# Host-side relayout of x1, x2 and wvT with the matching loads, tile shape and views, plus a longer TensorE warm-up

A Trainium2 kernel in Tile, reviewed for correctness before it was run.

## The reference

~~~python
import numpy as np
import jax
import jax.numpy as jnp
def _softmax(x, axis=-1):
    return jax.nn.softmax(x, axis=axis)
def _gelu(x):
    return jax.nn.gelu(x, approximate=True)
def _silu(x):
    return jax.nn.silu(x)
def _sigmoid(x):
    return jax.nn.sigmoid(x)
def _layernorm(x, axis=-1, eps=1e-05):
    m = jnp.mean(x, axis=axis, keepdims=True)
    v = jnp.var(x, axis=axis, keepdims=True)
    return (x - m) / jnp.sqrt(v + eps)
def _scatter_add(tgt, idx, src, axis=0):
    return tgt.at[idx].add(src)
def _segment_sum(src, seg, n):
    return jax.ops.segment_sum(src, seg, n)
kernel_name = 'mk_xattn_seq_d1_seqx_r2_d3dc25'
def setup_inputs(seed: int=0):
    np.random.seed(seed)
    _w = jnp.asarray
    def _rec_inputs():
        import jax
        import jax.numpy as jnp
        _rk = jax.random.key(seed)
        x = -0.0003929 + 0.9999 * jax.random.normal(jax.random.fold_in(_rk, 1), (8, 512, 1024), jnp.float32)
        _lenS = 512 - jax.random.randint(jax.random.fold_in(_rk, 7), (8,), 0, max(1, 512 // 4) + 1, jnp.int32)
        _lenS2 = 512 - jax.random.randint(jax.random.fold_in(_rk, 8), (8,), 0, max(1, 512 // 4) + 1, jnp.int32)
        _ctx_2048P = jax.random.normal(jax.random.fold_in(_rk, 11), (8, 16, 1024), jnp.float32)
        _ctx_2048c = jax.random.dirichlet(jax.random.fold_in(_rk, 511), 0.3 * jnp.ones((16,), jnp.float32), (8, 512))
        _ctx_2048t = jnp.einsum('bsk,bkd->bsd', _ctx_2048c, _ctx_2048P)
        _ctx_2048t = _ctx_2048t * jax.lax.rsqrt(jnp.mean(jnp.square(_ctx_2048t)) + 1e-12) * 0.953939
        ctx_2048 = 2.81802e-05 + 1.00001 * (_ctx_2048t + 0.3 * jax.random.normal(jax.random.fold_in(_rk, 611), (8, 512, 1024), jnp.float32))
        return (x, ctx_2048)
    x, ctx_2048 = _rec_inputs()
    def _L0_xattn_setup():
        import jax, jax.numpy as jnp
        import numpy as np
        B, C1, C2, N = (8, 512, 512, 1024)
        D = C2 // 8
        key = jax.random.key(seed)
        ks = jax.random.split(key, 8)
        s1 = 1.0 / np.sqrt(C1)
        s2 = 1.0 / np.sqrt(C2)
        return {'x1': jax.random.normal(ks[0], (B, C1, N), jnp.float32), 'x2': jax.random.normal(ks[1], (B, C2, N), jnp.float32), 'Wq': jax.random.uniform(ks[2], (D, C1), jnp.float32, -s1, s1), 'bq': jax.random.uniform(ks[3], (D,), jnp.float32, -s1, s1), 'Wk': jax.random.uniform(ks[4], (D, C2), jnp.float32, -s2, s2), 'bk': jax.random.uniform(ks[5], (D,), jnp.float32, -s2, s2), 'Wv': jax.random.uniform(ks[6], (C1, C2), jnp.float32, -s2, s2), 'bv': jax.random.uniform(ks[7], (C1,), jnp.float32, -s2, s2)}
    _L0_xattn_all = _L0_xattn_setup()
    _L0_xattn_in = {k: v for k, v in _L0_xattn_all.items() if k in ('Wq', 'bq', 'Wk', 'bk', 'Wv', 'bv')}
    del _L0_xattn_all
    return {'x': x, 'ctx_2048': ctx_2048, 'L0_xattn_Wq': _L0_xattn_in['Wq'], 'L0_xattn_bq': _L0_xattn_in['bq'], 'L0_xattn_Wk': _L0_xattn_in['Wk'], 'L0_xattn_bk': _L0_xattn_in['bk'], 'L0_xattn_Wv': _L0_xattn_in['Wv'], 'L0_xattn_bv': _L0_xattn_in['bv']}
def reference(x, ctx_2048, L0_xattn_Wq, L0_xattn_bq, L0_xattn_Wk, L0_xattn_bk, L0_xattn_Wv, L0_xattn_bv):
    import jax
    import jax.numpy as jnp
    def _L0_xattn_ref(x1, x2, Wq, bq, Wk, bk, Wv, bv):
        import jax, jax.numpy as jnp
        import numpy as np
        B, C1, C2, N = (8, 512, 512, 1024)
        D = C2 // 8
        q = jnp.einsum('bcn,dc->bnd', x1, Wq) + bq
        k = jnp.einsum('bcn,dc->bdn', x2, Wk) + bk[:, None]
        v = jnp.einsum('bcn,dc->bdn', x2, Wv) + bv[:, None]
        attn = jax.nn.softmax(jnp.einsum('bnd,bdm->bnm', q, k), axis=2)
        attn_out = jnp.einsum('bcm,bnm->bcn', v, attn)
        return attn_out + x1
    x = _L0_xattn_ref(x, ctx_2048, L0_xattn_Wq, L0_xattn_bq, L0_xattn_Wk, L0_xattn_bk, L0_xattn_Wv, L0_xattn_bv)
    return x
_drawn_inputs = setup_inputs
def setup_inputs(seed=0):
    import zlib
    import numpy as np
    out = dict(_drawn_inputs(seed))
    spreads = {}
    factors = {'L0_xattn_bq': 2.746, 'L0_xattn_bk': 8.0}
    for name, (base, spread) in spreads.items():
        noise = np.random.default_rng([zlib.crc32(name.encode()), seed]).standard_normal(out[name].shape)
        drawn = base * np.exp(spread * noise) if base else spread * noise
        out[name] = jnp.asarray(drawn.astype(out[name].dtype))
    for name, factor in factors.items():
        out[name] = (out[name] * factor).astype(out[name].dtype)
    return out
~~~

## The kernel before

This version passed the check below.

~~~python
from contextlib import ExitStack
import concourse.bass as bass
import concourse.tile as tile
from concourse import mybir
from concourse.bass import ts
from concourse.bass_isa import ReduceOp
from concourse._compat import with_exitstack
F32 = mybir.dt.float32
FR = mybir.dt.float32r
AF = mybir.ActivationFunctionType
ALU = mybir.AluOpType
T = 4096.0
SPLIT = 1.0 - 2.0**-13
FIRST = """
wh.0 VF.0.0 VF.1.0 wl.0 VF.0.1 VF.1.1 wd.0 w4.0 lwq wh.1 VF.0.2 VF.1.2 wl.1 VF.0.3 VF.1.3 wd.1 w4.1 ldx2.0
VF.2.0 VF.2.1 ldx2.1 lsd K xh.2 xh.3 bv ke xl.2 xl.3 jf.0 xd.2 xd.3 sy.4 sy.5 jf.1 vh.0 vl.0 vd.0 ldx1.0
VF.2.2 VF.2.3 jf.2 ldx1.1 Q kc qe kr qd kl VF.3.0 VF.3.1 VF.3.2 VF.3.3 jf.3 vh.1 vl.1 vd.1 VY.5 cy.5 VY.4 cy.4
VX.4 VX.5 +ldx1.1 qr ql S.0.0 S.0.1 S.0.2 S.0.5 S.0.7 Sc.0.0 Sc.0.1 Sc.0.2 jn.4 jn.5 vh.2 vl.2 vd.2 S.0.3
Sc.0.3 S.0.4 Sc.0.4 Sc.0.5 S.0.6 Sc.0.6 Sc.0.7 VX.7 sy.7 sy.6 +ldx1.0 +Q +qe VY.7 cy.7 VY.6 cy.6 S.1.0 Sc.1.0
S.1.4 S.1.1 Sc.1.1 S.1.3 S.1.5 F.0 T.0 L.0 L.1 E.0 E.1 es.0 F.1 VX.6 jn.6 jn.7 vh.3 vl.3 vd.3 +ldx2.0 S.1.2
Sc.1.2 Sc.1.3 Sc.1.4 Sc.1.5 RF.0.0 RF.0.1 RF.0.2 T.1 L.3 E.3 L.2 RF.0.3 RF.0.4 S.1.7 a1.0 a2.0 a3.0 tot.0
RF.0.5 S.1.6 Sc.1.6 Sc.1.7 F.2 +qd +qr +ql E.2 H.2 es.1 l.2 a1.1 d.2 RF.1.0 H.3 l.3 d.3 +ldx2.1 +K +ke +kc
RF.1.1 RF.1.2 RF.0.6 RF.0.7 RF.1.3 RF.1.4 RF.1.5 RF.1.6 RF.1.7 R.2.0 R.2.1 T.2 L.4 L.5 E.4 H.4 R.2.2 few.0
rec.0 r2.0 of.0 of.1 oa.0 oa.1 st.0 st.1 R.2.3 R.2.4 R.2.5 R.2.6 R.2.7 a2.1 a3.1 R.3.0 F.3 R.3.1 +kr +kl
+S.0.0 +S.0.2 R.3.2 l.4 d.4 T.3 L.6 L.7 E.5 H.5 es.2 l.5 a1.2 d.5 R.3.3 +Sc.0.0 R.3.4 +S.0.1 +Sc.0.1 +Sc.0.2
R.3.5 R.3.6 E.6 H.6 l.6 d.6 R.3.7 R.4.0 +S.0.3 +Sc.0.3 +S.0.4 +Sc.0.4 R.4.1 R.4.2 tot.1 few.1 R.4.3 +S.0.5
+Sc.0.5 +S.0.6 +Sc.0.6 a2.2 a3.2 tot.2 few.2 R.4.4 R.4.5 rec.1 r2.1 oy.2 oy.3 o.2 o.3 oa.2 oa.3 st.2 st.3
R.4.6 +S.0.7 +Sc.0.7 +F.0 +xh.0 +xl.0 +xd.0 R.4.7 +S.1.1 R.5.0 R.5.1 E.7 H.7 es.3 l.7 a1.3 d.7 rec.2 r2.2 oy.4
+T.0 +L.0 +L.1 +E.0 +E.1 R.5.2 R.5.3 o.4 oa.4 st.4 R.5.4 +F.1 R.5.5 R.5.6 R.5.7 oy.5 o.5 oa.5 st.5 R.6.0 R.6.1
R.6.2 R.6.3 R.6.4 R.6.5 R.6.6 a2.3 a3.3 +S.1.0 +Sc.1.0 +Sc.1.1 R.6.7 oy.6 o.6 R.7.0 R.7.1 R.7.2 R.7.3 +xh.2
+xl.2 R.7.4 R.7.5 R.7.6 +xh.3 +xh.1 +xl.1 +xd.1 +sy.0 +T.1 +L.2 +L.3 +xd.2 R.7.7 oy.7 o.7 +S.1.3 tot.3 few.3
rec.3 +sy.1 +S.1.2 +Sc.1.2 +Sc.1.3 +es.0 +a1.0 +sy.3
"""
MIDDLE = """
VY.0 cy.0 VX.0 jn.0 sy.2 xl.3 -r2.3 -os.7 VX.1 VY.1 cy.1 jn.1 vh.0 xd.3 S.1.4 Sc.1.4 +ldx1.0 sy.5 VY.2 cy.2
VX.2 +ldx1.1 S.1.5 Sc.1.5 vl.0 vd.0 VY.3 cy.3 VX.3 jn.2 jn.3 H.1 l.1 d.1 E.3 a2.0 a3.0 S.1.6 Sc.1.6 VX.4 vh.1
vl.1 vd.1 -oa.7 -st.7 VY.5 cy.5 VX.5 sy.4 VY.4 cy.4 jn.4 jn.5 S.1.7 Sc.1.7 F.2 E.2 es.1 VX.6 H.0 l.0 d.0 tot.0
few.0 rec.0 vh.2 vl.2 vd.2 sy.7 +Q VX.7 sy.6 VY.6 cy.6 jn.6 VY.7 R.0.0 a1.1 a2.1 R.0.1 R.0.2 cy.7 jn.7 vh.3
R.0.3 +ldx2.0 T.2 L.4 E.4 R.0.4 a3.1 R.0.5 vl.3 vd.3 +ldx2.1 R.1.0 +qe +qd F.3 R.1.1 tot.1 few.1 L.5 R.1.2
-os.6 -oa.6 -st.6 R.1.3 R.1.4 R.0.6 R.0.7 R.1.5 r2.0 oy.0 o.0 oa.0 st.0 R.1.6 R.1.7 H.2 l.2 d.2 E.5 es.2 a1.2
+qr +ql H.3 l.3 d.3 H.5 +K +ke +kc R.2.0 R.2.1 R.2.2 R.2.3 R.2.4 T.3 L.6 L.7 oy.1 o.1 oa.1 st.1 R.2.5 rec.1
H.4 l.4 d.4 R.2.6 R.2.7 a2.2 R.3.0 R.3.1 R.3.2 R.3.3 R.3.4 R.3.5 R.3.6 E.6 H.6 R.3.7 E.7 a3.2 R.4.0 es.3 a1.3
R.4.1 +kr +kl +S.0.0 +S.0.2 +Sc.0.0 l.5 d.5 H.7 l.7 d.7 R.4.2 +S.0.1 +Sc.0.1 +Sc.0.2 r2.1 oy.2 oy.3 R.4.3
tot.2 few.2 rec.2 R.4.4 o.2 oa.2 st.2 a2.3 a3.3 R.4.5 r2.2 +S.0.3 +Sc.0.3 +S.0.5 R.4.6 R.4.7 oy.4 l.6 o.3
+xh.0 +xl.0 +xd.0 R.5.0 +S.0.4 +Sc.0.4 +Sc.0.5 R.5.1 R.5.2 tot.3 few.3 R.5.3 R.5.4 d.6 +S.0.7 +S.0.6 +Sc.0.6
+Sc.0.7 +F.0 +T.0 R.5.5 oa.3 st.3 R.5.6 R.5.7 oy.5 o.5 oa.5 st.5 rec.3 R.6.0 o.4 oa.4 st.4 +xh.1 +xl.1 R.6.1
+S.1.0 +Sc.1.0 R.6.2 +xh.3 +S.1.1 +Sc.1.1 +L.1 R.6.3 +F.1 R.6.4 +S.1.2 +Sc.1.2 R.6.5 R.6.6 R.6.7 +L.0 +xd.1
+xh.2 +xl.2 R.7.0 +sy.0 oy.6 o.6 R.7.1 +S.1.3 +Sc.1.3 R.7.2 +E.1 R.7.3 +T.1 +L.2 +L.3 R.7.4 +E.0 +es.0 +a1.0
R.7.5 +sy.1 R.7.6 R.7.7 oy.7 o.7 +xd.2 +sy.3
"""
LAST = """
VY.0 VX.0 H.1 cy.0 jn.0 sy.2 -r2.3 -os.7 xl.3 VX.1 VY.1 cy.1 jn.1 S.1.4 Sc.1.4 lt xd.3 H.0 l.1 vh.0 vl.0 VY.2
VX.2 l.0 cy.2 jn.2 E.3 sy.4 VY.3 cy.3 VX.3 jn.3 vd.0 sy.5 d.0 S.1.5 Sc.1.5 VY.4 VX.4 cy.4 S.1.6 -oa.7 -st.7
sy.6 vh.1 vl.1 E.2 es.1 a1.1 VY.5 cy.5 VX.5 a2.0 S.1.7 vd.1 VY.6 VX.6 jn.4 jn.5 VX.7 sy.7 VY.7 R.0.0 R.0.1
R.0.2 R.0.3 Sc.1.6 Sc.1.7 F.2 vh.2 vl.2 -os.6 -oa.6 -st.6 a3.0 a2.1 cy.6 jn.6 d.1 R.1.0 R.1.1 R.1.2 R.1.3 H.2
cy.7 jn.7 vh.3 T.2 L.4 E.4 a3.1 vd.2 R.0.4 R.1.4 R.0.5 R.1.5 l.2 tot.0 few.0 vl.3 H.4 H.3 rec.0 vd.3 R.0.6
R.1.6 R.0.7 R.1.7 L.5 tot.1 d.2 R.2.0 R.2.1 R.2.2 R.2.3 R.2.4 R.2.5 R.2.6 R.2.7 F.3 E.5 es.2 a1.2 few.1 rec.1
r2.0 oy.0 o.0 oa.0 st.0 l.3 d.3 R.3.0 R.3.1 R.3.2 R.3.3 R.3.4 R.3.5 R.3.6 R.3.7 oy.1 o.1 T.3 L.6 E.6 oa.1 st.1
L.7 E.7 es.3 a1.3 r2.1 oy.2 l.4 d.4 R.4.0 R.4.1 R.4.2 R.4.3 R.4.4 R.4.5 R.4.6 R.4.7 a2.2 a3.2 tot.2 few.2 o.2
oa.2 st.2 H.5 l.5 d.5 R.5.0 R.5.1 R.5.2 R.5.3 R.5.4 R.5.5 R.5.6 R.5.7 oy.3 o.3 oa.3 H.6 l.6 a2.3 a3.3 tot.3
few.3 rec.2 d.6 R.6.0 R.6.1 R.6.2 R.6.3 R.6.4 R.6.5 R.6.6 R.6.7 r2.2 oy.4 oy.5 o.4 o.5 oa.4 oa.5 st.4 st.3
st.5 H.7 l.7 d.7 R.7.0 R.7.7 rec.3 r2.3 oy.6 oy.7 t.6 t.7 o.6 o.7 p.7 st.6 st.7 sq.7
"""
@with_exitstack
def kernel_body(
    ctx: ExitStack,
    tc: tile.TileContext,
    x1: bass.AP,
    x1T: bass.AP,
    x2: bass.AP,
    wqk: bass.AP,
    bqk: bass.AP,
    wvT: bass.AP,
    bv: bass.AP,
    outT: bass.AP,
):
    nc = tc.nc
    P = 128
    B, C, N = x1.shape
    D = wqk.shape[3]
    CT = C // P
    MT = N // P
    H = 512
    QN = 256
    lo, hi = slice(0, D), slice(D, 2 * D)
    left, right = slice(0, QN), slice(QN, C)
    const = ctx.enter_context(tc.tile_pool(name="const", bufs=1))
    sb = ctx.enter_context(tc.tile_pool(name="sb", bufs=1))
    psum = ctx.enter_context(tc.tile_pool(name="psum", bufs=1, space=bass.MemoryType.PSUM))
    wqk_sb = const.tile([P, 2, CT, D], F32, name="wqk_sb")
    bqk_sb = const.tile([P, 2], F32, name="bqk_sb")
    warm = const.tile([P, P], mybir.dt.bfloat16, name="warm")
    spark = const.tile([P, 1], F32, name="spark")
    seed = const.tile([P, C], F32, name="bv_seed")
    w = {k: const.tile([P, CT, C], FR, name=f"w{k}") for k in "hld"}
    wraw, wtmp = {}, {}
    BUFS = {"X": 3, "Y": 3, "sc": 2, "raw": 2, "top": 2, "kh": 5, "kl": 5, "kd": 4, "es": 2, "few": 2, "r": 2, "y": 2, "o": 3, "x": 2}
    LATE = (6, 7)
    def f32(t):
        return t.bitcast(F32)
    def new(shape, tag, name, dtype=F32):
        return sb.tile(shape, dtype, tag=tag, name=name, bufs=BUFS.get(tag, 1))
    def bank(tag, name):
        return psum.tile([P, H], F32, tag=tag, name=name, bufs=BUFS[tag])
    class Batch:
        def __init__(self, b):
            self.b = b
            self.first = b == 0
            self.final = b == B - 1
            self.x1, self.x2, self.ps = {}, {}, {}
            self.half, self.fold, self.top, self.es, self.den, self.few, self.r = {}, {}, {}, {}, {}, {}, {}
            self.c, self.e, self.v, self.v4 = {}, {}, {}, {}
            self.X, self.Y, self.y, self.o = {}, {}, {}, {}
        def ldx1(self, h):
            src = x1[self.b].rearrange("(t p) n -> p t n", p=P)[:, :, ts(h, H)]
            if not self.first:
                self.x1[h] = t = new([P, CT, H], "x", f"x1_{self.b}_{h}")
                nc.sync.dma_start(t, src)
                return
            self.x1[h] = []
            for z in range(2):
                t = new([P, 2, H], f"v{'hl'[z]}{2 + h}", f"x1_0_{h}{z}")
                nc.sync.dma_start(t, src[:, 2 * z : 2 * z + 2])
                self.x1[h].append(t)
        def ldx2(self, h):
            src = x2[self.b].rearrange("(t p) n -> p t n", p=P)[:, :, ts(h, H)]
            part = slice(QN, H) if self.first and h == 0 else slice(0, H)
            if h not in self.x2:
                self.x2[h] = new([P, CT, H], "x", f"x2_{self.b}_{h}")
            nc.sync.dma_start(self.x2[h][:, :, part], src[:, :, part])
        def hx(self, c):
            if c == 0:
                self.x2[0] = new([P, CT, H], "x", "x2_0_0")
            nc.sync.dma_start(self.x2[0][:, c, 0:QN], x2[0, ts(c, P), 0:QN])
        def hw(self, c):
            if c % 2 == 0:
                wraw[c // 2] = new([P, 2, C], "kd", f"w_raw{c // 2}")
            nc.scalar.dma_start(wraw[c // 2][:, c % 2, :], wvT[:, c, :])
        def lwq(self):
            nc.sync.dma_start(wqk_sb, wqk)
            nc.sync.dma_start(bqk_sb, bqk)
        def lsd(self):
            nc.sync.dma_start(seed, bv.broadcast_to([P, C]))
        def bv(self):
            nc.scalar.mul(seed, seed, T)
        def wh(self, z):
            nc.scalar.activation(w["h"][:, 2 * z : 2 * z + 2], wraw[z], AF.Copy, scale=SPLIT)
        def wl(self, z):
            wtmp[z] = new([P, 2, C], "kl", f"w_low{z}")
            nc.vector.tensor_tensor(wtmp[z], wraw[z], f32(w["h"][:, 2 * z : 2 * z + 2]), ALU.subtract)
        def wd(self, z):
            at = slice(2 * z, 2 * z + 2)
            nc.vector.scalar_tensor_tensor(w["d"][:, at], wtmp[z], -T, f32(w["h"][:, at]), ALU.mult, ALU.add)
        def w4(self, z):
            nc.scalar.mul(w["l"][:, 2 * z : 2 * z + 2], wtmp[z], -T)
        def project(self, which, x):
            self.ps[which] = ps = bank("sc", f"ps_{'qk'[which]}_{self.b}")
            for c in range(CT):
                for h, r in ((0, lo), (1, hi)):
                    nc.tensor.matmul(
                        ps[r, :], wqk_sb[:, which, c, :], x(h, c), start=(c == 0), stop=(c == CT - 1)
                    )
        def take_out(self, which):
            t = new([P, N], "es" if self.first else "v4", f"{'qk'[which]}_{self.b}")
            for h, r in ((0, lo), (1, hi)):
                nc.scalar.activation(
                    t[r, ts(h, H)], self.ps[which][r, :], AF.Identity, bias=bqk_sb[r, which : which + 1]
                )
            return t
        def repeat(self, t):
            for h, r, o in ((0, lo, hi), (1, hi, lo)):
                nc.sync.dma_start(t[o, ts(h, H)], t[r, ts(h, H)])
        def Q(self):
            if self.first:
                self.project(0, lambda h, c: self.x1[h][c // 2][:, c % 2, :])
            else:
                self.project(0, lambda h, c: self.x1[h][:, c, :])
        def qe(self):
            self.q = self.take_out(0)
        def qd(self):
            self.repeat(self.q)
        def qr(self):
            self.qa = new([P, N], "qA", f"qa_{self.b}", FR)
            nc.scalar.activation(self.qa, self.q, AF.Copy, scale=SPLIT)
        def ql(self):
            nc.vector.tensor_tensor(self.qa[hi, :], self.q[hi, :], f32(self.qa[hi, :]), ALU.subtract)
        def K(self):
            self.project(1, lambda h, c: self.x2[h][:, c, :])
        def ke(self):
            self.k = self.take_out(1)
        def kc(self):
            self.repeat(self.k)
        def kr(self):
            self.kh = new([P, N], "kH", f"kh_{self.b}", FR)
            nc.scalar.activation(self.kh, self.k, AF.Copy, scale=SPLIT)
        def kl(self):
            self.klow = new([P, N], "k", f"kl_{self.b}", FR)
            nc.vector.tensor_tensor(self.klow, self.k, f32(self.kh), ALU.subtract)
        def S(self, h, i):
            self.ps[h, i] = ps = bank("Y" if self.first and i % 2 else "sc", f"ps_s_{self.b}_{h}_{i}")
            for z, k in enumerate((self.kh, self.klow)):
                nc.tensor.matmul(ps, k[:, ts(i, P)], self.qa[:, ts(h, H)], start=(z == 0), stop=(z == 1))
        def Sc(self, h, i):
            if h not in self.half:
                self.half[h] = new([P, 2, MT, QN], "raw", f"e_{self.b}_{h}")
            nc.scalar.copy(self.half[h][:, :, i, :], self.ps[h, i].rearrange("p (q n) -> p q n", q=2))
        def quarter(self, Q):
            return self.half[Q // 2][:, Q % 2]
        def F(self, Q):
            r = self.quarter(Q)
            self.fold[Q] = f = new([P, 2, QN], "fold", f"max_{self.b}_{Q}")
            nc.vector.tensor_tensor(f, r[:, 0:2, :], r[:, 2:4, :], ALU.max)
            for g in (4, 6):
                nc.vector.tensor_tensor(f, f, r[:, g : g + 2, :], ALU.max)
            nc.vector.tensor_tensor(f[:, 0, :], f[:, 0, :], f[:, 1, :], ALU.max)
        def T(self, Q):
            self.top[Q] = new([P, QN], "top", f"top_{self.b}_{Q}")
            nc.gpsimd.partition_all_reduce(self.top[Q], self.fold[Q][:, 0, :], P, ReduceOp.max)
        def unit(self, u):
            return self.quarter(u // 2)[:, :, ts(u % 2, P)]
        def L(self, u):
            e = self.unit(u)
            top = self.top[u // 2][:, ts(u % 2, P)].unsqueeze(1).to_broadcast([P, MT, P])
            nc.vector.tensor_tensor(e, e, top, ALU.subtract)
        def E(self, u):
            nc.scalar.activation(self.unit(u), self.unit(u), AF.Exp)
        def H(self, u):
            self.e[u] = {"h": new([P, MT, P], "kh", f"eh_{self.b}_{u}", FR)}
            nc.scalar.activation(self.e[u]["h"], self.unit(u), AF.Copy, scale=SPLIT)
        def l(self, u):
            self.e[u]["l"] = new([P, MT, P], "kl", f"el_{self.b}_{u}", FR)
            nc.vector.tensor_tensor(self.e[u]["l"], self.unit(u), f32(self.e[u]["h"]), ALU.subtract)
        def d(self, u):
            e = self.e[u]
            e["d"] = new([P, MT, P], "kd", f"ed_{self.b}_{u}", FR)
            nc.vector.scalar_tensor_tensor(e["d"], f32(e["l"]), -T, f32(e["h"]), ALU.mult, ALU.add)
        def es_(self, Q):
            self.es[Q] = new([P, 4, QN], "es", f"es_{self.b}_{Q}")
            nc.scalar.copy(self.es[Q], self.quarter(Q)[:, 0:4, :])
        def a1(self, Q):
            nc.gpsimd.dma_start(self.es[Q], self.quarter(Q)[:, 4:8, :], accum_op=ALU.add)
        def join(self, Q, g):
            es = self.es[Q]
            nc.vector.tensor_tensor(es[:, 0:g, :], es[:, 0:g, :], es[:, g : 2 * g, :], ALU.add)
        def a2(self, Q):
            self.join(Q, 2)
        def a3(self, Q):
            self.join(Q, 1)
        def tot(self, Q):
            self.den[Q] = new([P, QN], "den", f"den_{self.b}_{Q}")
            nc.gpsimd.partition_all_reduce(self.den[Q], self.es[Q][:, 0, :], P, ReduceOp.add)
        def few_(self, Q):
            self.few[Q] = new([P, 2], "few", f"few_{self.b}_{Q}")
            for t in range(2):
                nc.sync.dma_start(self.few[Q][:, t : t + 1], self.den[Q][0:1, ts(t, P)])
        def rec(self, Q):
            self.r[Q] = new([P, 2, 2], "r", f"r_{self.b}_{Q}")
            nc.vector.reciprocal(self.r[Q][:, 0, :], self.few[Q])
        def r2(self, Q):
            r = self.r[Q]
            nc.scalar.mul(r[:, 1, :], r[:, 0, :], 1.0 / T)
            nc.scalar.mul(r[:, 0, :], r[:, 0, :], 1.0 + 1.0 / T)
        def chunk(self, k):
            return self.x2[k // 2][:, :, ts(k % 2, QN)]
        def xh(self, k):
            self.c[k] = {"h": new([P, CT, QN], "kh", f"xh_{self.b}_{k}", FR)}
            nc.scalar.activation(self.c[k]["h"], self.chunk(k), AF.Copy, scale=-SPLIT)
        def xl(self, k):
            self.c[k]["l"] = new([P, CT, QN], "kl", f"xl_{self.b}_{k}", FR)
            nc.vector.tensor_tensor(self.c[k]["l"], self.chunk(k), f32(self.c[k]["h"]), ALU.add)
        def xd(self, k):
            c = self.c[k]
            c["d"] = new([P, CT, QN], "kd", f"xd_{self.b}_{k}", FR)
            nc.vector.scalar_tensor_tensor(c["d"], f32(c["l"]), T, f32(c["h"]), ALU.mult, ALU.add)
        def VF(self, j, c):
            if c == 0:
                self.X[j] = bank("X", f"ps_v_{self.b}_{j}")
            nc.tensor.matmul(
                self.X[j], self.chunk(j // 2)[:, c, ts(j % 2, P)], wraw[c // 2][:, c % 2, :],
                start=(c == 0), stop=(c == CT - 1),
            )
        def pair(self, j):
            if j % 2 == 0:
                tag = ("kh" if j < 4 else "kl") if self.first else "v4"
                self.v4[j // 2] = new([P, 2, C], tag, f"v4_{self.b}_{j // 2}")
            return self.v4[j // 2][:, j % 2, :]
        def jf(self, j):
            nc.vector.scalar_tensor_tensor(self.pair(j), self.X[j], T, seed, ALU.mult, ALU.add)
        def sy(self, j):
            self.Y[j] = bank("Y", f"ps_vY_{self.b}_{j}")
            nc.scalar.copy(self.Y[j], seed)
        def vpass(self, j, z, ps, start, stop):
            for c in range(CT):
                nc.tensor.matmul(
                    ps, self.c[j // 2][z][:, c, ts(j % 2, P)], w[z][:, c, :],
                    start=(start and c == 0), stop=(stop and c == CT - 1), skip_group_check=True,
                )
        def VY(self, j):
            self.vpass(j, "d", self.Y[j], False, True)
        def VX(self, j):
            self.X[j] = bank("X", f"ps_vX_{self.b}_{j}")
            self.vpass(j, "h", self.X[j], True, False)
            self.vpass(j, "l", self.X[j], False, True)
        def cy(self, j):
            self.y[j] = new([P, C], "y", f"vy_{self.b}_{j}")
            nc.scalar.copy(self.y[j], self.Y[j])
        def jn(self, j):
            nc.vector.scalar_tensor_tensor(self.pair(j), self.X[j], -(T + 1.0), self.y[j], ALU.mult, ALU.add)
        def vh(self, p):
            self.v[p] = {"h": new([P, 2, C], f"vh{p}", f"vh_{self.b}_{p}", FR)}
            nc.scalar.activation(self.v[p]["h"], self.v4[p], AF.Copy, scale=SPLIT / T)
        def vl(self, p):
            v = self.v[p]
            v["l"] = new([P, 2, C], f"vl{p}", f"vl_{self.b}_{p}", FR)
            nc.vector.scalar_tensor_tensor(v["l"], f32(v["h"]), -T, self.v4[p], ALU.mult, ALU.add)
        def vd(self, p):
            v = self.v[p]
            v["d"] = new([P, 2, C], f"vd{p}", f"vd_{self.b}_{p}", FR)
            nc.vector.tensor_tensor(v["d"], f32(v["h"]), f32(v["l"]), ALU.subtract)
        def ends(self, u):
            return self.final and u == MT - 1
        def rpass(self, u, m, z, ps, start, stop):
            nc.tensor.matmul(
                ps, self.e[u][z][:, m, :], self.v[m // 2][z][:, m % 2, :], start=start, stop=stop,
                skip_group_check=True,
            )
        def R(self, u, m):
            top = MT - 1
            if m == 0:
                self.X[u] = bank("X", f"ps_oX_{self.b}_{u}")
                self.Y[u] = bank("Y", f"ps_oY_{self.b}_{u}")
            if self.ends(u) and m == 0:
                for i in range(MT):
                    self.rpass(u, i, "d", self.Y[u], i == 0, i == top)
            elif self.ends(u) and m == top:
                for i in range(MT):
                    self.rpass(u, i, "h", self.X[u], i == 0, False)
                    self.rpass(u, i, "l", self.X[u], False, i == top)
            elif not self.ends(u):
                self.rpass(u, m, "d", self.Y[u], m == 0, m == top)
                self.rpass(u, m, "h", self.X[u], m == 0, False)
                self.rpass(u, m, "l", self.X[u], False, m == top)
        def RF(self, u, m):
            if m == 0:
                self.X[u] = bank("X", f"ps_o_{self.b}_{u}")
            nc.tensor.matmul(
                self.X[u], self.unit(u)[:, m, :], self.v4[m // 2][:, m % 2, :],
                start=(m == 0), stop=(m == MT - 1),
            )
        def share(self, u, k):
            return self.r[u // 2][:, k, u % 2 : u % 2 + 1]
        def fresh(self, u):
            self.o[u] = new([P, C], "o", f"o_{self.b}_{u}")
            return self.o[u]
        def of(self, u):
            nc.scalar.activation(self.fresh(u), self.X[u], AF.Copy, scale=self.share(u, 1))
        def late(self, u):
            return u in LATE and not self.final
        def given(self, u):
            return self.final and u >= MT - 2
        def oy(self, u):
            self.y[u] = new([P, C], "y", f"oy_{self.b}_{u}")
            if self.late(u):
                nc.scalar.copy(self.y[u], self.Y[u])
            else:
                nc.scalar.activation(self.y[u], self.Y[u], AF.Identity, scale=self.share(u, 1))
        def lt(self):
            t = new([P, CT, H], "x", "x1T_last")
            self.x1t = {MT - 2 + i: t[:, i, :] for i in range(2)}
            src = x1T[self.b].rearrange("(u p) c -> p u c", p=P)[:, MT - 2 :, :]
            nc.sync.dma_start(t[:, 0:2, :], src)
        def t(self, u):
            nc.vector.tensor_tensor(self.y[u], self.x1t[u], self.y[u], ALU.subtract)
        def leave(self, u, o, at):
            scale = T + 1.0 if self.late(u) else self.share(u, 0)
            sign = ALU.add if self.given(u) else ALU.subtract
            nc.vector.scalar_tensor_tensor(
                o[:, at], self.X[u][:, at], scale, self.y[u][:, at], ALU.mult, sign
            )
        def o_(self, u):
            self.leave(u, self.fresh(u), left if self.ends(u) else slice(0, C))
        def p(self, u):
            self.o[u, 1] = new([P, C], "o", f"o_{self.b}_{u}_right")
            self.leave(u, self.o[u, 1], right)
        def os(self, u):
            nc.scalar.mul(self.o[u], self.o[u], self.share(u, 1))
        def oa(self, u):
            nc.gpsimd.dma_start(self.o[u], x1T[self.b, ts(u, P), :], accum_op=ALU.add)
        def st(self, u):
            at = left if self.ends(u) else slice(0, C)
            nc.sync.dma_start(outT[self.b, ts(u, P), at], self.o[u][:, at])
        def sq(self, u):
            nc.sync.dma_start(outT[self.b, ts(u, P), right], self.o[u, 1][:, right])
    def begin():
        for c in range(CT):
            states[0].hx(c)
            states[0].hw(c)
        nc.vector.memset(warm, 0.0)
        nc.vector.memset(spark, 0.0)
        for i, times in enumerate((3, 2, 2)):
            ps = bank("Y", f"ps_warm{i}")
            for k in range(times):
                nc.tensor.matmul(
                    ps, warm, warm.unsqueeze(1).to_broadcast([P, 4, P]), start=(k == 0), stop=(k == times - 1)
                )
        nc.scalar.activation(spark, spark, AF.Exp)
    states = [Batch(b) for b in range(B)]
    fields = {"es", "few", "o"}
    def follow(words, b):
        for word in words.split():
            at = b + {"-": -1, "+": 1}.get(word[0], 0)
            name, *args = word.lstrip("+-").split(".")
            getattr(states[at], name + "_" * (name in fields))(*map(int, args))
    with tc.manual_schedule():
        begin()
        follow(FIRST, 0)
        for b in range(1, B - 1):
            follow(MIDDLE, b)
        follow(LAST, B - 1)
_OUT = (8, 1024, 512)
def kernel(x, ctx_2048, L0_xattn_Wq, L0_xattn_bq, L0_xattn_Wk, L0_xattn_bk, L0_xattn_Wv, L0_xattn_bv):
    import numpy as _np
    import concourse.bacc as _bacc
    import concourse.tile as _tile
    from concourse.bass_utils import run_bass_kernel_spmd as _run
    laid = {
        "x1": _np.asarray(x),
        "x1T": _np.asarray(x).transpose(0, 2, 1),
        "x2": _np.asarray(ctx_2048),
        "wqk": _np.stack([_np.asarray(L0_xattn_Wq), _np.asarray(L0_xattn_Wk)]).reshape(2, 64, 4, 128).transpose(3, 0, 2, 1),
        "bqk": _np.stack([_np.asarray(L0_xattn_bq), _np.asarray(L0_xattn_bk)] * 2).reshape(2, 2, 64).transpose(0, 2, 1).reshape(128, 2),
        "wvT": _np.asarray(L0_xattn_Wv).reshape(512, 4, 128).transpose(2, 1, 0),
        "bv": _np.asarray(L0_xattn_bv).reshape(1, 512),
    }
    nc = _bacc.Bacc("TRN2", target_bir_lowering=False, num_devices=1, dynamic_dma_scratch_size=4096)
    arrays, args = {}, []
    for name, a in laid.items():
        a = _np.ascontiguousarray(a)
        arrays[f"in_{name}_dram"] = a
        args.append(nc.dram_tensor(f"in_{name}_dram", a.shape, mybir.dt.from_np(a.dtype), kind="ExternalInput").ap())
    args.append(nc.dram_tensor("out_0_dram", _OUT, F32, kind="ExternalOutput").ap())
    with _tile.TileContext(nc) as tc:
        kernel_body(tc, *args)
    r = _run(nc, [arrays], core_ids=[0])
    return r.results[0]["out_0_dram"].transpose(0, 2, 1)
~~~

## The change

The change makes each `ldx1` and `ldx2` load read one long contiguous run per partition instead of several strided ones. The host reorders `x1` to (batch, partition, half, channel tile, column), `x2` to (batch, partition, quarter, channel tile, column) and `wvT` to (channel tile, partition, output). The SBUF tile for `x2` becomes `[P, 2, CT, QN]`, so a 256-column chunk is contiguous, and the K projection reads across the two chunks. Three more warm-up matmuls keep TensorE busy until the first operands arrive.

~~~diff
--- before.py
+++ after.py
@@ -75,9 +75,9 @@
     outT: bass.AP,
 ):
     nc = tc.nc
     P = 128
-    B, C, N = x1.shape
+    B, N, C = x1T.shape
     D = wqk.shape[3]
     CT = C // P
     MT = N // P
     H = 512
@@ -111,9 +111,9 @@
             self.half, self.fold, self.top, self.es, self.den, self.few, self.r = {}, {}, {}, {}, {}, {}, {}
             self.c, self.e, self.v, self.v4 = {}, {}, {}, {}
             self.X, self.Y, self.y, self.o = {}, {}, {}, {}
         def ldx1(self, h):
-            src = x1[self.b].rearrange("(t p) n -> p t n", p=P)[:, :, ts(h, H)]
+            src = x1[self.b, :, h]
             if not self.first:
                 self.x1[h] = t = new([P, CT, H], "x", f"x1_{self.b}_{h}")
                 nc.sync.dma_start(t, src)
                 return
@@ -122,21 +122,21 @@
                 t = new([P, 2, H], f"v{'hl'[z]}{2 + h}", f"x1_0_{h}{z}")
                 nc.sync.dma_start(t, src[:, 2 * z : 2 * z + 2])
                 self.x1[h].append(t)
         def ldx2(self, h):
-            src = x2[self.b].rearrange("(t p) n -> p t n", p=P)[:, :, ts(h, H)]
-            part = slice(QN, H) if self.first and h == 0 else slice(0, H)
+            src = x2[self.b, :, ts(h, 2)]
+            part = slice(1, 2) if self.first and h == 0 else slice(0, 2)
             if h not in self.x2:
-                self.x2[h] = new([P, CT, H], "x", f"x2_{self.b}_{h}")
-            nc.sync.dma_start(self.x2[h][:, :, part], src[:, :, part])
+                self.x2[h] = new([P, 2, CT, QN], "x", f"x2_{self.b}_{h}")
+            nc.sync.dma_start(self.x2[h][:, part], src[:, part])
         def hx(self, c):
             if c == 0:
-                self.x2[0] = new([P, CT, H], "x", "x2_0_0")
-            nc.sync.dma_start(self.x2[0][:, c, 0:QN], x2[0, ts(c, P), 0:QN])
+                self.x2[0] = new([P, 2, CT, QN], "x", "x2_0_0")
+            nc.sync.dma_start(self.x2[0][:, 0, c, :], x2[0, :, 0, c])
         def hw(self, c):
             if c % 2 == 0:
                 wraw[c // 2] = new([P, 2, C], "kd", f"w_raw{c // 2}")
-            nc.scalar.dma_start(wraw[c // 2][:, c % 2, :], wvT[:, c, :])
+            nc.scalar.dma_start(wraw[c // 2][:, c % 2, :], wvT[c])
         def lwq(self):
             nc.sync.dma_start(wqk_sb, wqk)
             nc.sync.dma_start(bqk_sb, bqk)
         def lsd(self):
@@ -184,9 +184,9 @@
             nc.scalar.activation(self.qa, self.q, AF.Copy, scale=SPLIT)
         def ql(self):
             nc.vector.tensor_tensor(self.qa[hi, :], self.q[hi, :], f32(self.qa[hi, :]), ALU.subtract)
         def K(self):
-            self.project(1, lambda h, c: self.x2[h][:, c, :])
+            self.project(1, lambda h, c: self.x2[h][:, :, c, :])
         def ke(self):
             self.k = self.take_out(1)
         def kc(self):
             self.repeat(self.k)
@@ -260,9 +260,9 @@
             r = self.r[Q]
             nc.scalar.mul(r[:, 1, :], r[:, 0, :], 1.0 / T)
             nc.scalar.mul(r[:, 0, :], r[:, 0, :], 1.0 + 1.0 / T)
         def chunk(self, k):
-            return self.x2[k // 2][:, :, ts(k % 2, QN)]
+            return self.x2[k // 2][:, k % 2]
         def xh(self, k):
             self.c[k] = {"h": new([P, CT, QN], "kh", f"xh_{self.b}_{k}", FR)}
             nc.scalar.activation(self.c[k]["h"], self.chunk(k), AF.Copy, scale=-SPLIT)
         def xl(self, k):
@@ -396,9 +396,9 @@
             states[0].hx(c)
             states[0].hw(c)
         nc.vector.memset(warm, 0.0)
         nc.vector.memset(spark, 0.0)
-        for i, times in enumerate((3, 2, 2)):
+        for i, times in enumerate((4, 3, 3)):
             ps = bank("Y", f"ps_warm{i}")
             for k in range(times):
                 nc.tensor.matmul(
                     ps, warm, warm.unsqueeze(1).to_broadcast([P, 4, P]), start=(k == 0), stop=(k == times - 1)
@@ -423,14 +423,14 @@
     import concourse.bacc as _bacc
     import concourse.tile as _tile
     from concourse.bass_utils import run_bass_kernel_spmd as _run
     laid = {
-        "x1": _np.asarray(x),
+        "x1": _np.asarray(x).reshape(8, 4, 128, 2, 512).transpose(0, 2, 3, 1, 4),
         "x1T": _np.asarray(x).transpose(0, 2, 1),
-        "x2": _np.asarray(ctx_2048),
+        "x2": _np.asarray(ctx_2048).reshape(8, 4, 128, 4, 256).transpose(0, 2, 3, 1, 4),
         "wqk": _np.stack([_np.asarray(L0_xattn_Wq), _np.asarray(L0_xattn_Wk)]).reshape(2, 64, 4, 128).transpose(3, 0, 2, 1),
         "bqk": _np.stack([_np.asarray(L0_xattn_bq), _np.asarray(L0_xattn_bk)] * 2).reshape(2, 2, 64).transpose(0, 2, 1).reshape(128, 2),
-        "wvT": _np.asarray(L0_xattn_Wv).reshape(512, 4, 128).transpose(2, 1, 0),
+        "wvT": _np.asarray(L0_xattn_Wv).reshape(512, 4, 128).transpose(1, 2, 0),
         "bv": _np.asarray(L0_xattn_bv).reshape(1, 512),
     }
     nc = _bacc.Bacc("TRN2", target_bir_lowering=False, num_devices=1, dynamic_dma_scratch_size=4096)
     arrays, args = {}, []
~~~

## The check

The check is the build for the chip, then a run in the instruction-level simulator with its race detector on. The run must end, and the outputs must be finite and agree with the reference within bounds. The ways it can end:

A. it passes
B. a data race: two accesses to the same memory (SBUF, PSUM or DRAM) that nothing orders, a PSUM bank conflict among them
C. a semaphore race: a wait that different increments can meet, or an increment or clear that is not ordered with a wait and can change what the wait sees
D. deadlock or hang: instructions wait on each other for ever, whether the build finds the cycle, the simulator stops, or the run times out
E. NaN or inf turns up in an output or on the way
F. wrong values: finite, but they differ from the reference by more than the check allows
G. a read of memory that was never written or still holds another tile's data, or an access out of bounds
H. the build refuses the kernel: no space, an operand or instruction that the hardware rules do not allow, or a check of the builder such as low-precision accumulation
I. the chip stops the program with an error

## The review, before the run

The arithmetic, the schedule strings and the pools are unchanged. The risk lies in index maps, operand shapes and write coverage of the new tile.

**Host layouts.** `x1` is reshaped to (8, 4, 128, 2, 512) and transposed by (0, 2, 3, 1, 4), giving [b, p, h, t, n] with channel t·128+p and column h·512+n. `x1[self.b, :, h]` is then [128, 4, 512], as the old rearrange produced. For batch 0, `src[:, 2 * z : 2 * z + 2]` still selects two channel tiles.

`x2` becomes [b, p, k, t, n] with column k·256+n. `x2[self.b, :, ts(h, 2)]` takes quarters 2h and 2h+1, shape [128, 2, 4, 256], which matches the tile. `wvT` with (1, 2, 0) is [c, p, o], and `wvT[c]` equals the old `wvT[:, c, :]`.

`B, N, C = x1T.shape` reads (8, 1024, 512). This line had to change because `x1` is now 5-D, and it unpacks in the right order.

**Coverage of the first x2 tile.** The four `hx(c)` calls write `self.x2[0][:, 0, c, :]` from `x2[0, :, 0, c]`, filling chunk 0 completely. `ldx2.0` in batch 0 uses `slice(1, 2)` and fills chunk 1. `h not in self.x2` is false there, so no second tile is made. VF.0 and VF.1 read chunk 0. VF.2 and VF.3 read chunk 1 after `ldx2.0`, and K follows both loads. No byte is read unwritten.

**Consumers.** `chunk(k)` is `[:, k % 2]` of tile k//2, shape [P, CT, QN], the shape xh, xl and xd expect. VF slices it as `[:, c, ts(j % 2, P)]`, giving [128, 128]. No other method reads `self.x2` with the old index order.

**K projection, the least trusted place.** The moving operand `self.x2[h][:, :, c, :]` is [128, 2, 256] with steps 1024 and 1, against a flat [64, 512] PSUM output. It has 512 columns, so one bank holds it. The order is chunk then column, which is column order within the half. The builder already accepts a 3-D moving operand with a flat output: the warm-up passes `warm.unsqueeze(1).to_broadcast([P, 4, P])` into `[P, H]`. The partition still comes from dim 0 only, as the Trainium skill's "SBUF — State Buffer" requires.

**DMA shapes.** The x2 load is nominally 4-D, but both sides are contiguous per partition (2·4·256 fp32 = 8 KiB) and merge to two dims. The x1 load also has 8 KiB runs, or 4 KiB in batch 0. `wvT[c]` is a flat 65,536-element DRAM block, as each `x1T[self.b, ts(u, P), :]` read already was. Descriptor counts fall, so the limit in the Trainium skill's "DMA: Bandwidth & Descriptors" moves further away.

**Slots and ordering.** Tag "x" keeps 2 slots. `[P, 2, CT, QN]` and `[P, CT, H]` are both 8 KiB, so SBUF use and slot rotation are as before. `lt` still makes an 8 KiB tile. The count and engine order of DMAs are unchanged, and Tile adds the waits. There are no hand-written semaphores to miscount.

**Warm-up.** (4, 3, 3) gives ten matmuls instead of seven, in the same three "Y" banks. Each group has one start at k == 0 and one stop at the last k. `warm` is set to 0.0 before use, and the results are never read. The later `sy` and S tiles reuse these banks through normal tile releases. S begins with `start=True`; `sy` is followed by VY without a start, as before. Neither the extra matmuls nor their zeros change which columns have written-bits set, since each group already covered the whole bank on all 128 partitions.

**Numerics.** Every operand carries the same values, and each K output accumulates in the same c order, so results should match the version that passed.

**Race detector.** The new views narrow or keep the overlap between writers and readers. Chunk 0 and chunk 1 are disjoint byte ranges of one tile.

Chances: A 94%, B 1%, C 0.5%, D 0.5%, E 0.5%, F 1%, G 0.5%, H 1.5%, I 0.5%.

Forecast: A

## The result

The version passed the check. It also gave the right result on a Trainium2 chip.

## Which parts matter

Each of these was run through the same check:

- the change without its part at lines 79 to 79 (from `B, C, N = x1.shape`) of the kernel before: was refused by the build ("ValueError: too many values to unpack (expected 3) /   line 443, in kernel: kernel_body(tc, *args) /   line 79, in kernel_body: B, C, N = x1.shape")
- the change without its part at lines 115 to 115 (from `src = x1[self.b].rearrange("(t p) n -> p t n", p=P)[:, :, ts(h, H)]`) of the kernel before: was refused by the build ("ValueError: Input dims and shape must have the same length. input_dims = [["t", "p"], ["n"]], input_shape = [128, 2, 4, 512] /   line 443, in kernel: kernel_body(tc, *args) /   line 416, in kernel_body: follow(FIRST, 0)")
- the change without its part at lines 126 to 138 (from `src = x2[self.b].rearrange("(t p) n -> p t n", p=P)[:, :, ts(h, H)]`) of the kernel before: was refused by the build ("IndexError: slice (Some(0), Some(256), None) for dimension 2 is out of range [0, 4] for [8, 128, 4, 4, 256] /   line 443, in kernel: kernel_body(tc, *args) /   line 415, in kernel_body: begin()")

## Why

The change permutes data on the host and renames axes in the kernel. It holds if every view names the same elements as before, every byte of the new `x2` tile is written before it is read, and the new operand forms are legal. The check passed, and the chip gave the right result.

**Host order against kernel views.** `x2` goes to [b, p, quarter, channel tile, column], so `x2[self.b, :, ts(h, 2)]` is [128, 2, 4, 256]. That is the shape of the tile `new([P, 2, CT, QN], "x", ...)`. `x1[self.b, :, h]` is [128, 4, 512], and `wvT[c]` is [128, 512].

Three runs show that the two sides have to move together:
- With `B, C, N = x1.shape` kept, the build stopped on "too many values to unpack (expected 3)", because `x1` now has five dims.
- With the old `x1` rearrange kept, it stopped on input_shape = [128, 2, 4, 512], reached through `follow(FIRST, 0)`.
- With lines 126 to 138 kept, it stopped on "slice (Some(0), Some(256), None) for dimension 2 is out of range [0, 4]". The trace leads into `begin()`, whose `hx` slices `0:QN` on the third dim. That run therefore ended before `ldx2` was called, and it says nothing about the old `wvT[:, c, :]` on its own.

These are all mismatches of rank or size. The numerical half, that each index carries the right meaning, is decided by the passing run. In `x2` the quarter count and the channel-tile count are both 4. A host transpose of (0, 2, 1, 3, 4) would keep the shape [8, 128, 4, 4, 256], so no shape test would object, and wrong channels would be fed in (not run).

**Coverage of the first tile.** `hx(0)` to `hx(3)` fill `self.x2[0][:, 0, c, :]`. `ldx2.0` then uses `part = slice(1, 2)` for chunk 1 and makes no second tile, because `h not in self.x2` is false. VF.0 and VF.1 use `chunk(0)`; VF.2, VF.3 and `K` come after `ldx2.0` in `FIRST`. Had `part` kept its old bounds of 256 and 512, it would have sliced a dim of size 2 out of range (not run alone).

**K projection.** `self.x2[h][:, :, c, :]` is 2 × 256 = 512 columns, chunk first. That is column order within the half, and it fills one bank. The warm-up already passed a 3-D moving operand of 4 × 128 columns, so the form was accepted before the change.

**Space.** The new `x2` tile is 2 · 4 · 256 · 4 = 8192 bytes per partition, as is `[P, CT, H]`. Tag "x" therefore keeps its size and its two slots.

**Warm-up.** The counts (4, 3, 3) still make three groups, one for each of the three "Y" buffers. Each group starts at k == 0 and covers all 512 columns on 128 partitions. This coverage matters: `sy` writes the seed by ScalarE, and `VY` adds to it with `start` False. The Trainium skill's "PSUM — Partial Sum Buffer" says that such a matmul adds only where the written-bit is set, and that ScalarE and VectorE writes do not set it. More matmuls per group leave those bits as they were. Fewer groups, or narrower ones, could have left a bank's bits clear (not run).

**Not settled.** No timing is shown, so neither the longer contiguous reads nor the three extra matmuls are shown to help. The `chunk`, `K`, `wvT` and warm-up parts have no run of their own.

## On a chip

Little is left open on correctness, because the version also gave the right result on a Trainium2 chip. Speed is open: no timing from the simulator or the chip is shown, so the gain from longer contiguous runs rests on nothing shown.

## The review in hindsight

The forecast was right. The deciding step was to write out each host transpose as an index map and then match every reader of `self.x2` to the new axis order, ending with "No other method reads `self.x2` with the old index order." The byte-by-byte coverage of the first tile closed the unwritten-read question. The warm-up's 3-D moving operand closed the doubt about the K projection with a line that had already passed.

The review's remark that the unpacking line "had to change because `x1` is now 5-D" is confirmed by the run without it.

One gap is real but harmless here. The shape comparisons for `x2` do not by themselves separate quarter from channel tile, since both have size 4. The review derived the order from the transpose and so got it right, but it did not point out that the builder cannot check this axis pair.

## What to carry to other kernels

When a host relayout and the kernel's views change together, write the index map for each array and follow it to every reader, including shape unpacking at the top of the kernel. The runs here show the build refusing a half-made relayout when rank or size no longer fits. Such a refusal depends on a differing rank or size, so a swap of equal-sized axes, or a different split order of one axis, needs to be checked by hand or by comparing values. When warm-up matmuls share PSUM banks with a seeded accumulation, check that they still cover the same banks, columns and partitions, because on trn2 ScalarE and VectorE writes do not set the written-bits.
